# A change to a kernel

A Trainium2 kernel in raw Bass. Each change is traced through the code before it is run; then its result is given, and at the end why.

## The inputs

From the reference program:

~~~python
kernel_name = 'mk_sandwich_d1_jaxref_r4_d12b7d'
~~~

The reference program's inputs, by name, type and shape:

~~~text
L0_attn_query: float32 [8, 1024, 256]
L0_attn_mask: int32 [2, 512]
L0_attn_q_w: float32 [256, 256]
L0_attn_q_b: float32 [256]
L0_attn_k_w: float32 [256, 256]
L0_attn_k_b: float32 [256]
L0_attn_v_w: float32 [256, 256]
L0_attn_v_b: float32 [256]
L0_attn_out_w: float32 [256, 256]
L0_attn_out_b: float32 [256]
L0_ffn_gate_w: float32 [16, 256]
L0_ffn_w_gate: float32 [16, 256, 128]
L0_ffn_w_up: float32 [16, 256, 128]
L0_ffn_w_down: float32 [16, 128, 256]
L0_ffn_sw_gate: float32 [256, 128]
L0_ffn_sw_up: float32 [256, 128]
L0_ffn_sw_down: float32 [128, 256]
~~~

## The kernel

This version passes the check below. Parts that the changes do not touch are left out, as marked.

~~~python
import concourse.bass as bass
from concourse import mybir
from contextlib import ExitStack
BATCHES, SEQ, D = 8, 1024, 256
HEADS = 16
DH = D // HEADS
CH = 128
CHUNKS = SEQ // CH
HALF = SEQ // 2
HC = HALF // CH
KD = D // 128
QUADS = HEADS // 4
STEPS = 2 * QUADS
# ... lines 14 to 19 left out
TOKENS = BATCHES * SEQ
GROUP = 512
GROUPS = TOKENS // GROUP
EPS = 1e-5
RSQRT_SEED = 0x5F3759DF
F32 = mybir.dt.float32
F32R = mybir.dt.float32r
I32 = mybir.dt.int32
ALU = mybir.AluOpType
ACT = mybir.ActivationFunctionType
# ... lines 30 to 53 stand in the diff
def attention_stage(nc, x, x1, wq, wk, wv, wo, biases, ob, ident_dram):
    xv = x.rearrange("(n p) d -> p n d", p=CH)
    x1v = x1.rearrange("(n p) d -> p n d", p=CH)
    ctx = ExitStack()
    with ctx:
        def sb(name, shape, dt=F32):
            return ctx.enter_context(nc.sbuf_tensor(name, shape, dt))
        def pb(name, shape):
            return ctx.enter_context(nc.psum_tensor(name, shape, F32))
        def sem(name):
            return ctx.enter_context(nc.semaphore(name))
        ident = sb("ident", [128, 128])
        w_parts = {n: [sb(f"w{n}_hi", [128, KD, D], F32R), sb(f"w{n}_lo", [128, KD, D], F32R)] for n in "qkvo"}
        bias_raw = sb("bias_raw", [128, 3, KD])
        bias = sb("bias", [128, 3, KD])
        out_bias = sb("out_bias", [128, 2, D])
        x_in = sb("x_in", [128, CHUNKS, D])
        xT = [sb("xT_hi", [128, KD, SEQ], F32R), sb("xT_lo", [128, KD, SEQ], F32R)]
# ... lines 72 to 77 left out
        v_quad = [sb(f"v_quad{q}", [128, CHUNKS, 4 * VW + 16]) for q in range(QUADS)]
        probs = [sb(f"probs{i}", [128, 4, HALF]) for i in range(2)]
        row_max = [sb(f"row_max{f}", [128, 4 * HC]) for f in range(2)]
        shift_row = [sb(f"shift_row{f}", [4 * HC, CH], F32R) for f in range(2)]
        o_sb = sb("o_sb", [128, HALF])
# ... lines 83 to 101 stand in the diff
        o_bank = pb("o_bank", [128, HALF])
        job_bank = pb("job_bank", [128, 512])
        first_bank = [job_bank, o_bank]
        passed = {e: sem(f"passed_{e}") for e in ("dve", "pool", "sp")}
        const_loaded = sem("const_loaded")
        ones_set = sem("ones_set")
        stacks_set = sem("stacks_set")
        bias_set = sem("bias_set")
        weights_split = sem("weights_split")
# ... lines 111 to 118 stand in the diff
        pool_chain = sem("pool_chain")
        x1_stored = sem("x1_stored")
        stack_loaded = [sem(f"stack_loaded{q}") for q in range(QUADS)]
        v_copied = sem("v_copied")
        st_ready = sem("st_ready")
        exp_done = sem("exp_done")
        pv_done = sem("pv_done")
        smax_ready = sem("smax_ready")
        smax_read = sem("smax_read")
        recip_ready = sem("recip_ready")
        shift_loaded = sem("shift_loaded")
        o_stored = sem("o_stored")
# ... lines 131 to 136 stand in the diff
        block = ctx.enter_context(nc.Block())
        @block.sync
        def _(sp):
            sp.dma_start(x_in[:, :, :], xv[:, 0:CHUNKS, :]).then_inc(x_loaded, 16)
# ... lines 141 to 149 left out
            def load_stack(B, q, first):
                m = q // 2
                sp.wait_ge(job_read["QK"], nth("QK", B, 4 * m + 3))
                if not first:
                    sp.wait_ge(st_ready, 4 * (UNITS * (B - 1) + 16 * (q + 1)))
                for j in range(4):
                    h, p, base = 4 * q + j, j // 2, 64 * (j % 2)
                    src = slice(DH * (h % 8), DH * (h % 8) + DH)
                    for rows, pair in ((0, slice(0, 4, 2)), (16, slice(1, 3)), (48, slice(0, 4, 3))):
                        sp.dma_start(qk_stack[q][base + rows:base + rows + DH, p, :, :].bitcast(F32),
                                     qk_parts[src, m, pair, :].bitcast(F32)).then_inc(stack_loaded[q], 16)
                for base in (0, 64):
                    sp.dma_start(qk_stack[q][base + 32:base + 33, :, 0, :].bitcast(F32),
                                 qk_stack[q][base + 33:base + 34, :, 0, :].bitcast(F32)).then_inc(stack_loaded[q], 16)
# ... lines 164 to 170 left out
            def load_residual(B, f):
                wait_apart(sp, x1_stored, 16 * (2 * B + f + 1), passed["sp"])
                sp.dma_start(x_res[:, :, :], xv[:, bass.ds(B * CHUNKS + f * HC, HC), :]).then_inc(res_loaded, 16)
            def store_x1(B, f):
                wait_apart(sp, x1_ready, 2 * B + f + 2, passed["sp"])
                sp.dma_start(x1v[:, bass.ds(B * CHUNKS + f * HC, HC), :], x_res[:, :, :]).then_inc(x1_stored, 16)
# ... lines 177 to 182 left out
            def batch(b, first, last, next_last):
                if not first:
                    load_residual(b - 1, 0)
# ... lines 186 to 195 stand in the diff
                if not last:
# ... lines 197 to 212 stand in the diff
            store_x1(BATCHES - 1, 0)
            load_residual(BATCHES - 1, 1)
            store_x1(BATCHES - 1, 1)
            sp.wait_ge(x1_stored, 16 * (2 * BATCHES + 1))
        @block.tensor
        def _(pe):
            mm = nc.tensor.matmul
            before = []
# ... lines 221 to 242 left out
            def pv(U, S, s, kc):
                q = s // 2
                if kc == 0 and not (isinstance(S, int) and S == 0):
                    pe.wait_ge(o_stored, S)
                pe.wait_ge(exp_done, 4 * U + 4)
                for j in range(4):
# ... lines 249 to 259 stand in the diff
                    for c in range(HC):
                        last = nc.tensor.transpose(job_bank[:, c * CH:(c + 1) * CH],
# ... lines 262 to 276 stand in the diff
                elif kind == "SH":
                    pe.wait_ge(smax_read, 2 * CHUNKS * nth("SH", B, i))
                    last = nc.tensor.transpose(job_bank[0:4 * HC, 0:CH], row_max[i % 2][:, :], ident[:, :])
                elif kind == "OT":
                    pe.wait_ge(o_stored, nth("OT", B, i))
                    for c in range(HC):
                        last = nc.tensor.transpose(job_bank[:, c * CH:(c + 1) * CH], o_sb[:, c * CH:(c + 1) * CH], ident[:, :])
                elif kind == "CT":
                    f, k = i // 2, i % 2
                    pe.wait_ge(job_read["OT"], nth("OT", B, 6 + f))
                    for c in range(HC):
                        last = nc.tensor.transpose(job_bank[:, c * CH:(c + 1) * CH],
# ... lines 289 to 301 stand in the diff
                    pe.wait_ge(weights_split, 9)
                job(kind, 0, i, job_bank=first_bank[n % 2], banks=2)
            pe.wait_ge(job_read["QK"], nth("QK", 0, 7))
            before.clear()
# ... lines 306 to 316 left out
            def batch(b, first, last):
                for u in range(UNITS):
                    s, kc = u // CHUNKS, u % CHUNKS
# ... lines 320 to 341 left out
                    pv(U, S, s, kc)
                    scores(2)
# ... lines 344 to 352 stand in the diff
            for i in range(2):
                job("CT", BATCHES - 1, i)
            for i in range(2):
                job("OP", BATCHES - 1, i)
# ... lines 357 to 361 left out
        def _(act):
            def job(kind, B, i, job_bank=job_bank):
                act.wait_ge(job_ready[kind], nth(kind, B, i))
                if kind == "XT":
                    half, k = i // 2, i % 2
                    if not (isinstance(B, int) and B == 0):
                        act.wait_ge(job_ready["V"], nth("V", B - 1, 3))
                    nc.scalar.activation(xT[0][:, k, half * HALF:(half + 1) * HALF], job_bank[:, :],
                                         ACT.Identity).then_inc(job_hi["XT"], 1)
                elif kind == "QK":
                    m, half, n = i // 4, i // 2 % 2, i % 2
                    if i == 0 and not (isinstance(B, int) and B == 0):
                        act.wait_ge(stack_loaded[3], STACK_INC * B)
                    nc.scalar.activation(compact["qk"[n]][0][:, m, half * HALF:(half + 1) * HALF], job_bank[:, :],
                                         ACT.Identity, bias=bias[:, n, m:m + 1]).then_inc(job_hi["QK"], 1)
                elif kind == "V":
                    if i == 0 and not (isinstance(B, int) and B == 0):
                        act.wait_ge(v_copied, QUADS * B)
                    nc.scalar.activation(v_stage[:, 2 * i:2 * i + 2, :, 0:DH],
                                         job_bank[:, :].rearrange("p (c h d) -> p c h d", c=2, h=HEADS),
                                         ACT.Copy).then_inc(job_read["V"], 1)
                elif kind == "CT":
# ... lines 384 to 389 stand in the diff
            for n, (kind, i) in enumerate(FIRST_JOBS):
                job(kind, 0, i, first_bank[n % 2])
            for i in range(4):
                job("V", 0, i, first_bank[(i + 1) % 2])
            def store_o(S):
                act.wait_ge(pv_done, CHUNKS * S)
                if not (isinstance(S, int) and S == 1):
                    act.wait_ge(job_ready["OT"], S - 1)
                nc.scalar.activation(o_sb[:, :], o_bank[:, :], ACT.Copy).then_inc(o_stored, 1)
            def batch(b, first, last):
                for u in range(UNITS):
                    s, kc = u // CHUNKS, u % CHUNKS
                    U, S = UNITS * b + u, STEPS * b + s
                    for i in range(4):
                        act.wait_ge(st_ready, 4 * U + i + 1)
                        if i == 0 and U >= 2:
                            act.wait_ge(pv_done, U - 1)
                        nc.scalar.activation(probs[kc % 2][:, ORDER[i], :], st_bank[i % RING][:, :],
# ... lines 408 to 470 stand in the diff
                at = HC * (2 * p + e) + c
                v.reduce_max(row_max[s % 2][:, at:at + 1], sm_bank[e][:, :], AX_X).then_inc(smax_read, 1)
            def job(kind, B, i, job_bank=job_bank):
                if kind in ("XT", "QK", "CT"):
                    dve.wait_ge(job_hi[kind], nth(kind, B, i))
                    if kind == "XT":
                        half, k = i // 2, i % 2
                        at = (slice(None), k, slice(half * HALF, (half + 1) * HALF))
                        v.tensor_tensor(xT[1][at], job_bank[:, :], xT[0][at].bitcast(F32),
                                        ALU.subtract).then_inc(job_read[kind], 1)
                    else:
                        if kind == "QK":
                            m, half, n = i // 4, i // 2 % 2, i % 2
                            at = (slice(None), m, slice(half * HALF, (half + 1) * HALF))
                            hi, lo, col = compact["qk"[n]][0][at], compact["qk"[n]][1][at], bias[:, n, m:m + 1]
                        else:
                            k = i % 2
                            hi, lo, col = cT[0][:, k, :], cT[1][:, k, :], bias[:, 2, k:k + 1]
# ... lines 489 to 495 stand in the diff
                    f = i % 2
                    S = STEPS * B + i
                    if not (isinstance(S, int) and S < 2):
                        dve.wait_ge(shift_loaded, 64 * (S - 1))
                    v.tensor_scalar(shift_row[f][:, :], job_bank[0:4 * HC, 0:CH], -1.0, None,
                                    ALU.mult).then_inc(job_read["SH"], 1)
                elif kind == "OT":
                    q, f = i // 2, i % 2
                    S = STEPS * B + i
                    o4 = job_bank[:, :].rearrange("p (c j w) -> p c j w", c=HC, j=4)
                    v.reciprocal(recip[:, :, :, :], o4[:, :, :, DH:DH + 1]).then_inc(recip_ready, 1)
                    if q == 0 and not (isinstance(B, int) and B == 0):
                        dve.wait_ge(job_ready["CT"], nth("CT", B - 1, 2 * f + 1))
                    dve.wait_ge(recip_ready, S + 1)
# ... lines 510 to 528 stand in the diff
            v.tensor_copy(bias[:, 1:3, :], bias_raw[:, 1:3, :]).then_inc(bias_set, 1)
            dve.wait_ge(bias_set, 2)
            dve.wait_ge(weights_split, 1)
            raw = {"q": scaled[:, :, :], "k": w_raw["k"], "v": w_raw["v"], "o": w_raw["o"]}
            for n in "qkvo":
                v.tensor_copy(w_parts[n][0][:, :, :], raw[n]).then_inc(weights_split, 1)
# ... lines 535 to 540 left out
            for S in range(2):
                for kc in range(CHUNKS):
                    reduce(S, S, kc, 1)
                    reduce(S, S, kc, 0)
                if S == 0:
                    job("SH", 0, 0)
            def batch(b, first, last):
                for u in range(UNITS):
# ... lines 549 to 588 stand in the diff
            def set_stacks(q):
                g.memset(v_quad[q][:, :, :], 1.0).then_inc(stacks_set, 1)
# ... lines 591 to 601 stand in the diff
                    wait_apart(pool, pv_done, UNITS * (B - 1) + 16 * (q + 1), passed["pool"])
                g.tensor_copy(v_quad[q][:, :, 0:4 * VW].rearrange("p c (h w) -> p c h w", h=4),
# ... lines 604 to 616 stand in the diff
            for q in range(1, QUADS):
                set_stacks(q)
            wait_apart(pool, stacks_set, 5 * QUADS, passed["pool"])
            for q in range(3):
# ... lines 621 to 639 stand in the diff
    GC = GROUP // CH
    WC = 3 * D
    ctx = ExitStack()
    with ctx:
        def sb(name, shape, dt=F32):
            return ctx.enter_context(nc.sbuf_tensor(name, shape, dt))
        def pb(name, shape):
            return ctx.enter_context(nc.psum_tensor(name, shape, F32))
        def sem(name):
            return ctx.enter_context(nc.semaphore(name))
# ... lines 650 to 657 left out
        x_in = sb("f_x_in", [128, GC, D])
        x_res = sb("f_x_res", [128, GC, D])
        x_sq = sb("x_sq", [128, D])
        xT = [[sb(f"f_xT_hi{i}", [128, KD, GROUP], F32R), sb(f"f_xT_lo{i}", [128, KD, GROUP], F32R)] for i in range(2)]
        stats = sb("f_stats", [128, GC, 6])
        mv = sb("f_mv", [128, GC, 2])
        var, rstd, newton = sb("f_var", [128, GC]), sb("f_rstd", [128, GC]), sb("f_newton", [128, GC])
# ... lines 665 to 685 left out
        job_bank = pb("f_job_bank", [128, 512])
# ... lines 687 to 691 left out
        S = {n: sem(n) for n in names}
        w_loaded = [sem(f"w_loaded{i}") for i in range(2)]
        cb_loaded = [sem(f"cb_loaded{i}") for i in range(4)]
        passed = {e: sem(f"f_passed_{e}") for e in ("dve", "pool", "sp")}
# ... lines 696 to 698 left out
        ROUTE = 1 + 2 * GC + 4
        @block.sync
        def _(sp):
# ... lines 702 to 742 left out
            def group(g, first, last):
                for e in range(EXPERTS):
                    load_cb(g, e)
                    if first and e + INTERLEAVE < ALL_E:
                        load_w(e + INTERLEAVE)
                    if e == 1 and not first:
                        load_res(g - 1)
                    if e == 9 and not last:
                        wait_apart(sp, S["xT_ready"], KD * (g + 2), passed["sp"])
                        if isinstance(g, int):
                            if g + 2 < GROUPS:
                                load_x(g + 2)
                        else:
                            load_x(g + 2)
                    if e == 12 and not first:
# ... lines 758 to 770 stand in the diff
        @block.tensor
        def _(pe):
            mm = nc.tensor.matmul
            before = []
            READ = {"XT": "xT_read", "LG": "lg_read", "CB": "cbT_read", "GT": "gT_read"}
            NTH = {"XT": KD, "LG": 1, "CB": 1, "GT": KD}
            def take_bank(kind, g, i):
                if before:
                    k0, g0, i0 = before.pop()
# ... lines 780 to 843 left out
            def group(g, par, first, last):
                if not first:
                    before.clear()
                    before.append(("CB", g, 0))
                for e in range(ALL_E):
                    if e + 2 < ALL_E:
                        gu(g, par, e + 2, first)
                    elif not last:
                        gu(g + 1, 1 - par, e + 2 - ALL_E, False)
                    if not last and e in (4, 6):
                        xt(g + 1, 1 - par, (e - 4) // 2)
                    if not last and e == 8:
                        lg(g + 1, 1 - par)
# ... lines 857 to 869 stand in the diff
            def split_hi(e):
                act.wait_ge(w_loaded[e % 2], 48 * (e // 2 + 1))
                a_(w[0][:, e, :], w_raw[e % 2][:, :], ACT.Copy).then_inc(S["w_hi_ready"], 1)
            def xt_hi(g, par, k):
                act.wait_ge(S["xT_ready"], KD * g + k + 1)
                if not (isinstance(g, int) and g < 2):
                    act.wait_ge(S["gu_ready"], ALL_E * (g - 1))
                a_(xT[par][0][:, k, :], job_bank[:, :], ACT.Identity).then_inc(S["xT_hi_ready"], 1)
# ... lines 878 to 924 left out
            def group(g, par, first, last):
                for e in range(ALL_E):
                    silu(g, par, e)
                    if e > 0:
                        h_hi(g, par, e - 1)
                    elif not first:
                        h_hi(g - 1, 1 - par, ALL_E - 1)
                    if e == 1 and not first:
                        store_y(g - 1)
                    if first and e + INTERLEAVE < ALL_E:
                        split_hi(e + INTERLEAVE)
                    if not last:
                        if e in (5, 6):
                            squares(g + 1, 2 * (e - 5))
                            squares(g + 1, 2 * (e - 5) + 1)
                        if e in (7, 9):
# ... lines 941 to 953 stand in the diff
        def _(dve):
            v = nc.vector
# ... lines 956 to 959 left out
            def rsqrt_step(n, dst, var_, source, guard, tmp, chain, base):
                if not (isinstance(base, int) and base + n == 0):
                    dve.wait_ge(chain, base + n)
                if n == 0:
                    ins = v.tensor_scalar(var_, source, guard[0], None, guard[1])
                elif n == 1:
                    ins = v.tensor_scalar(dst.bitcast(I32), var_.bitcast(I32), 1, None, ALU.logical_shift_right)
                elif n == 2:
                    ins = v.tensor_scalar(dst.bitcast(I32), dst.bitcast(I32), -1, RSQRT_SEED, ALU.mult, ALU.add)
                elif n % 3 == 0:
                    ins = v.scalar_tensor_tensor(tmp, dst, -0.5, dst, ALU.mult, ALU.mult)
                elif n % 3 == 1:
                    ins = v.tensor_tensor(tmp, tmp, var_, ALU.mult)
                else:
                    ins = v.scalar_tensor_tensor(dst, tmp, 1.5, dst, ALU.add, ALU.mult)
                ins.then_inc(chain, 1)
# ... lines 976 to 1093 left out
            def group(g, par, first, last):
                for e in range(ALL_E):
# ... lines 1096 to 1120 left out
                    if not first:
                        if e == 4:
                            y_stats(g - 1)
# ... lines 1124 to 1136 stand in the diff
                y_rstd(GROUPS - 1, n)
        @block.gpsimd
        def _(pool):
            gp = nc.gpsimd
            def norm_x(g):
                wait_apart(pool, S["ln_chain"], LN * (g + 1), passed["pool"])
# ... lines 1143 to 1145 left out
            def finish(g):
                wait_apart(pool, S["y_chain"], LN * (g + 1), passed["pool"])
                for c in range(GC):
                    gp.tensor_scalar(y[:, c, :], y[:, c, :], mv_y[:, c, 0:1], rstd_y[:, c:c + 1],
                                     ALU.subtract, ALU.mult).then_inc(S["y_normed"], 1)
                wait_apart(pool, S["f_res_loaded"], 16 * (g + 1), passed["pool"])
                wait_apart(pool, S["y_normed"], GC * (g + 1), passed["pool"])
                gp.tensor_tensor(x_res[:, :, :], y[:, :, :], x_res[:, :, :], ALU.add).then_inc(S["out_ready"], 1)
            pool.sem_inc(S["out_ready"], 1)
            norm_x(0)
            def group(g, first, last):
                if not last:
# ... lines 1158 to 1167 stand in the diff
    import concourse.bacc as bacc
    from concourse.bass_utils import run_bass_kernel_spmd
# ... lines 1170 to 1190 left out
~~~

## The check

Each version is built for the chip and then run in the instruction-level simulator with its race detector on. The run must end, and the outputs must be finite and agree with the reference within bounds. A version can fail by a data race, a semaphore race, a deadlock, NaN or inf, wrong values, a read of memory that it has not written, or a refusal by the build. The simulator fills memory that was never written with NaN and refuses most reads of bytes that still belong to an earlier tile.

## Change 1, to the kernel above

~~~diff
--- before.py
+++ after.py
@@ -30,24 +30,28 @@
 AX_X = mybir.AxisListType.X
 PARTS = [(0, 0), (1, 0), (0, 1)]
 JOBS = {
-    0: ("CT", -1, 0), 2: ("OT", -1, 7), 3: ("CT", -1, 1), 5: ("OP", -1, 0), 7: ("OP", -1, 1),
-    11: ("CT", -1, 2), 12: ("CT", -1, 3), 45: ("OP", -1, 2), 46: ("OP", -1, 3),
-    23: ("XT", 1, 0), 24: ("XT", 1, 1), 27: ("XT", 1, 2), 28: ("XT", 1, 3),
-    29: ("QK", 1, 0), 30: ("QK", 1, 1), 31: ("QK", 1, 2), 32: ("QK", 1, 3),
-    35: ("QK", 1, 4), 36: ("QK", 1, 5), 37: ("QK", 1, 6), 38: ("QK", 1, 7),
-    39: ("V", 1, 0), 40: ("V", 1, 1), 43: ("V", 1, 2), 44: ("V", 1, 3),
+    0: ("CT", -1, 0, None), 3: ("CT", -1, 1, None), 11: ("CT", -1, 2, None), 12: ("CT", -1, 3, None),
+    2: ("OT", -1, 7, None),
+    23: ("XT", 1, 0, None), 24: ("XT", 1, 1, None), 27: ("XT", 1, 2, None), 28: ("XT", 1, 3, None),
 }
 for _s in range(STEPS):
-    JOBS[8 * _s + 1] = ("SH", 0, _s + 1)
+    JOBS[8 * _s + 1] = ("SH", 0, _s + 1, None)
     if _s:
-        JOBS[8 * _s + 2] = ("OT", 0, _s - 1)
-X_STATS = {2: 0, 5: 1, 7: 2, 9: 3, 10: 4, 14: 5, 15: 6, 16: 7}
-A_STATS = {29: 0, 30: 1, 47: 2, 48: 3}
-RSTD = {17: ("x", 0), 18: ("x", 3), 19: ("x", 6), 20: ("x", 9),
-        31: ("a0", 0), 32: ("a0", 3), 36: ("a0", 6), 37: ("a0", 9),
-        51: ("a1", 0), 52: ("a1", 3), 53: ("a1", 6), 54: ("a1", 9)}
+        JOBS[8 * _s + 2] = ("OT", 0, _s - 1, None)
+for _kind, _off, _i, _at in (
+        ("OP", -1, 0, (5, 6, 7, 8)), ("OP", -1, 2, (15, 16, 20, 21)),
+        ("QK", 1, 0, (29, 30, 31, 32, 35, 36, 37, 38)), ("V", 1, 0, (39, 40, 43, 44, 45, 46, 47, 48)),
+        ("QK", 1, 4, (51, 52, 53, 54, 55, 56, 59, 60))):
+    for _n, _u in enumerate(_at):
+        JOBS[_u] = (_kind, _off, _i + _n // 2, _n % 2)
+X_STATS = {0: 0, 2: 1, 5: 2, 6: 3, 7: 4, 8: 5, 9: 6, 10: 7}
+A_STATS = {14: (0, 0), 15: (0, 1), 17: (0, 2), 20: (0, 3), 30: (1, 0), 32: (1, 1), 36: (1, 2), 38: (1, 3)}
+SEEDS = {16: "x", 21: "a0", 40: "a1"}
 FIRST_JOBS = [("XT", i) for i in range(4)] + [("QK", i) for i in range(8)]
 PER_BATCH = {"XT": 4, "QK": 8, "V": 4, "SH": 8, "OT": 8, "CT": 4, "OP": 4}
+def skipped(job, first, last):
+    kind, off, i, part = job
+    return off == -1 and first or off == 1 and last or last and kind == "SH" and i == STEPS
 def wait_apart(engine, semaphore, value, passed):
     engine.wait_ge(semaphore, value)
     engine.sem_inc(passed, 1)
@@ -83,19 +87,19 @@
         recip = sb("recip", [128, HC, 4, 1])
         ctx_tok = [sb(f"ctx_tok{f}", [128, HC, D]) for f in range(2)]
         cT = [sb("cT_hi", [128, KD, HALF], F32R), sb("cT_lo", [128, KD, HALF], F32R)]
-        attn_out = sb("attn_out", [128, HC, D])
+        attn_out = [sb(f"attn_out{f}", [128, HC, D]) for f in range(2)]
         x_res = sb("x_res", [128, HC, D])
         stats = sb("stats", [128, CHUNKS, 6])
-        stats_a = sb("stats_a", [128, HC, 6])
-        scaled = sb("scaled", [128, KD, D])
+        stats_a = [sb(f"stats_a{f}", [128, HC, 6]) for f in range(2)]
+        scaled = x_res[:, 0:KD, :]
         mv_x = sb("mv_x", [128, CHUNKS, 2])
-        mv_a = sb("mv_a", [128, HC, 2])
+        mv_a = [sb(f"mv_a{f}", [128, HC, 2]) for f in range(2)]
         rstd_x = sb("rstd_x", [128, CHUNKS])
-        rstd_a = sb("rstd_a", [128, HC])
+        rstd_a = [sb(f"rstd_a{f}", [128, HC]) for f in range(2)]
         newton = sb("newton", [128, CHUNKS])
-        newton_a = sb("newton_a", [128, HC])
+        newton_a = [sb(f"newton_a{f}", [128, HC]) for f in range(2)]
         var_x = sb("var_x", [128, CHUNKS])
-        var_a = sb("var_a", [128, HC])
+        var_a = [sb(f"var_a{f}", [128, HC]) for f in range(2)]
         w_raw = {n: probs[0][:, i, :].rearrange("p (k d) -> p k d", k=KD) for i, n in enumerate("qkvo")}
         st_bank = [pb(f"st_bank{i}", [128, HALF]) for i in range(RING)]
         sm_bank = [pb(f"sm_bank{e}", [128, SEQ]) for e in range(2)]
@@ -111,8 +115,11 @@
         x_loaded = sem("x_loaded")
         x_normed = sem("x_normed")
         mean_x_ready = sem("mean_x_ready")
-        ln_x_chain = sem("ln_x_chain")
-        ln_a_chain = sem("ln_a_chain")
+        stats_x_done = sem("stats_x_done")
+        stats_a_done = sem("stats_a_done")
+        seed_chain = sem("seed_chain")
+        rstd_chain = sem("rstd_chain")
+        op_biased = sem("op_biased")
         mean_a_ready = sem("mean_a_ready")
         res_loaded = sem("res_loaded")
         x1_ready = sem("x1_ready")
@@ -131,6 +138,11 @@
         job_ready = {k: sem(f"{k}_ready") for k in PER_BATCH}
         job_read = {k: sem(f"{k}_read") for k in PER_BATCH}
         job_hi = {k: sem(f"{k}_hi") for k in ("XT", "QK", "CT")}
+        seed_order = [("x", 0), ("x", 1)]
+        for B in range(BATCHES):
+            seed_order += ([("x", B + 2)] if B + 2 < BATCHES else []) + [("a0", B), ("a1", B)]
+        def seed_no(chain, B):
+            return seed_order.index((chain, B))
         def nth(kind, B, i):
             return B * PER_BATCH[kind] + (i + 1)
         STACK_INC = 16 * (4 * 3 + 2)
@@ -186,10 +198,15 @@
                 load_shift(b, 1)
                 if first:
                     sp.wait_ge(stacks_set, 5 * QUADS)
+                else:
+                    load_stack(b, 2, False)
                 load_stack(b, 3, first)
                 load_shift(b, 2)
                 load_shift(b, 3)
                 load_shift(b, 4)
+                if not first:
+                    store_x1(b - 1, 0)
+                    load_residual(b - 1, 1)
                 if not (last or next_last):
                     load_x(b + 2)
                 load_shift(b, 5)
@@ -197,16 +214,12 @@
                     load_stack(b + 1, 0, False)
                 load_shift(b, 6)
                 if not first:
-                    store_x1(b - 1, 0)
-                    load_residual(b - 1, 1)
+                    store_x1(b - 1, 1)
                 if not last:
                     load_stack(b + 1, 1, False)
                 load_shift(b, 7)
                 if not last:
-                    load_stack(b + 1, 2, False)
                     load_shift(b, 8)
-                if not first:
-                    store_x1(b - 1, 1)
             for b in range(BATCHES):
                 batch(b, b == 0, b == BATCHES - 1, b == BATCHES - 2)
             load_residual(BATCHES - 1, 0)
@@ -249,11 +262,13 @@
                     last = mm(o_bank[32 * j:32 * j + 32, :], v_quad[q][:, kc, VW * j:VW * j + 32],
                               probs[0 if kc % 2 == 0 else 1][:, j, :], start=(kc == 0), stop=(kc == CHUNKS - 1))
                 last.then_inc(pv_done, 1)
-            def job(kind, B, i, job_bank=job_bank, banks=1):
-                if len(before) == banks:
-                    k0, B0, i0 = before.pop(0)
-                    pe.wait_ge(job_read[k0], nth(k0, B0, i0))
-                before.append((kind, B, i))
+            def job(kind, B, i, part=None, job_bank=job_bank, banks=1):
+                if part != 1:
+                    if len(before) == banks:
+                        k0, B0, i0 = before.pop(0)
+                        pe.wait_ge(job_read[k0], nth(k0, B0, i0))
+                    before.append((kind, B, i))
+                parts = (0, 1) if part is None else (part,)
                 if kind == "XT":
                     half, k = i // 2, i % 2
                     pe.wait_ge(x_normed, B * CHUNKS + HC * (half + 1))
@@ -262,15 +277,18 @@
                                                    x_in[:, half * HC + c, k * 128:(k + 1) * 128], ident[:, :])
                 elif kind == "QK":
                     m, half, n = i // 4, i // 2 % 2, "qk"[i % 2]
-                    pe.wait_ge(job_read["XT"], nth("XT", B, 2 * half + 1))
+                    if part != 1:
+                        pe.wait_ge(job_read["XT"], nth("XT", B, 2 * half + 1))
+                    for k in parts:
+                        for t, (a, w) in enumerate(PARTS):
+                            last = mm(job_bank[:, :], w_parts[n][w][:, k, m * 128:(m + 1) * 128],
+                                      xT[a][:, k, half * HALF:(half + 1) * HALF],
+                                      start=(k == 0 and t == 0), stop=(k == KD - 1 and t == len(PARTS) - 1))
+                elif kind == "V":
+                    if part != 1:
+                        pe.wait_ge(job_read["XT"], nth("XT", B, 3))
                     steps = [(k, a, w) for k in range(KD) for a, w in PARTS]
-                    for t, (k, a, w) in enumerate(steps):
-                        last = mm(job_bank[:, :], w_parts[n][w][:, k, m * 128:(m + 1) * 128],
-                                  xT[a][:, k, half * HALF:(half + 1) * HALF], start=(t == 0), stop=(t == len(steps) - 1))
-                elif kind == "V":
-                    pe.wait_ge(job_read["XT"], nth("XT", B, 3))
-                    steps = [(k, a, w) for k in range(KD) for a, w in PARTS]
-                    for c in (2 * i, 2 * i + 1):
+                    for c in [2 * i + n for n in parts]:
                         for t, (k, a, w) in enumerate(steps):
                             last = mm(job_bank[:, (c % 2) * D:(c % 2 + 1) * D], xT[a][:, k, c * CH:(c + 1) * CH],
                                       w_parts["v"][w][:, k, :], start=(t == 0), stop=(t == len(steps) - 1))
@@ -289,13 +307,15 @@
                                                    ctx_tok[f][:, c, k * 128:(k + 1) * 128], ident[:, :])
                 else:
                     f, h = i // 2, i % 2
-                    pe.wait_ge(job_read["CT"], nth("CT", B, 2 * f + 1))
+                    if part != 1:
+                        pe.wait_ge(job_read["CT"], nth("CT", B, 2 * f + 1))
                     steps = [(k, a, w) for k in range(KD) for a, w in PARTS]
-                    for c in (2 * h, 2 * h + 1):
+                    for c in [2 * h + n for n in parts]:
                         for t, (k, a, w) in enumerate(steps):
                             last = mm(job_bank[:, (c % 2) * D:(c % 2 + 1) * D], cT[a][:, k, c * CH:(c + 1) * CH],
                                       w_parts["o"][w][:, k, :], start=(t == 0), stop=(t == len(steps) - 1))
-                last.then_inc(job_ready[kind], 1)
+                if part != 0:
+                    last.then_inc(job_ready[kind], 1)
             pe.wait_ge(const_loaded, 16 * 8)
             for n, (kind, i) in enumerate(FIRST_JOBS):
                 if (kind, i) == ("QK", 0):
@@ -344,9 +364,9 @@
                     maximum(0, 0)
                     maximum(0, 1)
                     scores(3)
-                    kind, off, i = JOBS.get(u, ("", 0, 0))
-                    if kind and not (off == -1 and first or off == 1 and last or last and kind == "SH" and i == STEPS):
-                        job(kind, b + off, i)
+                    if u in JOBS and not skipped(JOBS[u], first, last):
+                        kind, off, i, part = JOBS[u]
+                        job(kind, b + off, i, part)
             for b in range(BATCHES):
                 batch(b, b == 0, b == BATCHES - 1)
             job("OT", BATCHES - 1, 7)
@@ -384,6 +404,13 @@
                     k = i % 2
                     nc.scalar.activation(cT[0][:, k, :], job_bank[:, :], ACT.Identity,
                                          bias=bias[:, 2, k:k + 1]).then_inc(job_hi["CT"], 1)
+                elif kind == "OP":
+                    f, h = i // 2, i % 2
+                    if h == 0 and B > 0:
+                        act.wait_ge(x1_ready, 2 * B + f)
+                    nc.scalar.activation(attn_out[f][:, 2 * h:2 * h + 2, :],
+                                         job_bank[:, :].rearrange("p (c d) -> p c d", c=2),
+                                         ACT.Copy).then_inc(job_read["OP"], 1)
             act.wait_ge(weights_split, 9)
             act.wait_ge(bias_set, 2)
             act.wait_ge(ones_set, 1)
@@ -408,63 +435,51 @@
                                              ACT.Exp).then_inc(exp_done, 1)
                     if kc == 0 and not (first and s == 0):
                         store_o(S)
-                    if u - 1 in JOBS:
-                        kind, off, i = JOBS[u - 1]
-                        if kind in ("XT", "QK", "V", "CT") and not (off == -1 and first or off == 1 and last):
+                    if u - 1 in JOBS and not skipped(JOBS[u - 1], first, last):
+                        kind, off, i, part = JOBS[u - 1]
+                        if kind in ("XT", "QK", "V", "CT", "OP") and part != 0:
                             job(kind, b + off, i)
             for b in range(BATCHES):
                 batch(b, b == 0, b == BATCHES - 1)
             store_o(STEPS * BATCHES)
-            for i in range(4):
-                job("CT", BATCHES - 1, i)
+            for f in range(2):
+                for kind in ("CT", "OP"):
+                    for i in (2 * f, 2 * f + 1):
+                        job(kind, BATCHES - 1, i)
         @block.vector
         def _(dve):
             v = nc.vector
-            LN_X = CHUNKS + 12
-            LN_A = HC + 12
-            def rsqrt_step(n, dst, var, mv, tmp, chain, base):
-                if not (isinstance(base, int) and base + n == 0):
-                    dve.wait_ge(chain, base + n)
-                if n == 0:
-                    ins = v.tensor_scalar(var, mv, EPS, None, ALU.add)
-                elif n == 1:
-                    ins = v.tensor_scalar(dst.bitcast(I32), var.bitcast(I32), 1, None, ALU.logical_shift_right)
-                elif n == 2:
-                    ins = v.tensor_scalar(dst.bitcast(I32), dst.bitcast(I32), -1, RSQRT_SEED, ALU.mult, ALU.add)
-                elif n % 3 == 0:
-                    ins = v.scalar_tensor_tensor(tmp, dst, -0.5, dst, ALU.mult, ALU.mult)
-                elif n % 3 == 1:
-                    ins = v.tensor_tensor(tmp, tmp, var, ALU.mult)
-                else:
-                    ins = v.scalar_tensor_tensor(dst, tmp, 1.5, dst, ALU.add, ALU.mult)
-                ins.then_inc(chain, 1)
             def ln_x_stats(B, c):
                 if c == 0:
                     dve.wait_ge(x_loaded, 16 * (B + 1))
-                if not (isinstance(B, int) and B == 0):
-                    dve.wait_ge(x_normed, CHUNKS * B)
-                v.bn_stats(stats[:, c, :], x_in[:, c, :]).then_inc(ln_x_chain, 1)
+                    if B > 0:
+                        dve.wait_ge(x_normed, CHUNKS * B)
+                v.bn_stats(stats[:, c, :], x_in[:, c, :]).then_inc(stats_x_done, 1)
             def ln_x_aggr(B, c):
-                wait_apart(dve, ln_x_chain, LN_X * B + c + 1, passed["dve"])
+                wait_apart(dve, stats_x_done, CHUNKS * B + c + 1, passed["dve"])
                 v.bn_aggr(mv_x[:, c, :], stats[:, c, :]).then_inc(mean_x_ready, 1)
-            def ln_x_rstd(B, n):
-                if n == 0:
-                    dve.wait_ge(mean_x_ready, CHUNKS * (B + 1))
-                rsqrt_step(n, rstd_x[:, :], var_x[:, :], mv_x[:, :, 1], newton[:, :], ln_x_chain, LN_X * B + CHUNKS)
-            def ln_a_stats(B, i):
-                f, h = i // 2, i % 2
-                H = 2 * B + f
-                dve.wait_ge(job_read["OP"], nth("OP", B, i))
-                for c in (2 * h, 2 * h + 1):
-                    v.bn_stats(stats_a[:, c, :], attn_out[:, c, :]).then_inc(ln_a_chain, 1)
-                for c in (2 * h, 2 * h + 1):
-                    wait_apart(dve, ln_a_chain, LN_A * H + c + 1, passed["dve"])
-                    v.bn_aggr(mv_a[:, c, :], stats_a[:, c, :]).then_inc(mean_a_ready, 1)
-            def ln_a_rstd(B, f, n):
-                H = 2 * B + f
-                if n == 0:
-                    dve.wait_ge(mean_a_ready, HC * (H + 1))
-                rsqrt_step(n, rstd_a[:, :], var_a[:, :], mv_a[:, :, 1], newton_a[:, :], ln_a_chain, LN_A * H + HC)
+            def ln_a_stats(B, f, c):
+                wait_apart(dve, op_biased, PER_BATCH["OP"] * B + 2 * f + c // 2 + 1, passed["dve"])
+                if B > 0 and c == 0:
+                    dve.wait_ge(x1_ready, 2 * B + f)
+                v.bn_stats(stats_a[f][:, c, :], attn_out[f][:, c, :]).then_inc(stats_a_done, 1)
+            def ln_a_aggr(B, f, c):
+                wait_apart(dve, stats_a_done, HC * (2 * B + f) + c + 1, passed["dve"])
+                v.bn_aggr(mv_a[f][:, c, :], stats_a[f][:, c, :]).then_inc(mean_a_ready, 1)
+            def seed(n, var, mv, dst):
+                v.tensor_scalar(var, mv, EPS, None, ALU.add).then_inc(seed_chain, 1)
+                dve.wait_ge(seed_chain, 3 * n + 1)
+                v.tensor_scalar(dst.bitcast(I32), var.bitcast(I32), 1, None,
+                                ALU.logical_shift_right).then_inc(seed_chain, 1)
+                dve.wait_ge(seed_chain, 3 * n + 2)
+                v.tensor_scalar(dst.bitcast(I32), dst.bitcast(I32), -1, RSQRT_SEED, ALU.mult,
+                                ALU.add).then_inc(seed_chain, 1)
+            def seed_x(B):
+                dve.wait_ge(mean_x_ready, CHUNKS * (B + 1))
+                seed(seed_no("x", B), var_x[:, :], mv_x[:, :, 1], rstd_x[:, :])
+            def seed_a(B, f):
+                dve.wait_ge(mean_a_ready, HC * (2 * B + f + 1))
+                seed(seed_no(f"a{f}", B), var_a[f][:, :], mv_a[f][:, :, 1], rstd_a[f][:, :])
             def reduce(S, s, kc, e):
                 p, c = kc // HC, kc % HC
                 dve.wait_ge(smax_ready, 2 * (CHUNKS * S + kc) + (1 - e) + 1)
@@ -489,7 +504,7 @@
                         v.scalar_tensor_tensor(lo, job_bank[:, :], col, hi.bitcast(F32), ALU.add,
                                                ALU.subtract).then_inc(job_read[kind], 1)
                     return
-                if kind == "V":
+                if kind in ("V", "OP"):
                     return
                 dve.wait_ge(job_ready[kind], nth(kind, B, i))
                 if kind == "SH":
@@ -510,19 +525,12 @@
                     v.tensor_tensor(ctx_tok[f][:, :, 64 * q:64 * q + 64].rearrange("p c (j w) -> p c j w", j=4),
                                     o4[:, :, :, 0:DH], recip[:, :, :, :].to_broadcast([128, HC, 4, DH]),
                                     ALU.mult).then_inc(job_read["OT"], 1)
-                else:
-                    f, h = i // 2, i % 2
-                    if h == 0:
-                        dve.wait_ge(x1_ready, 2 * B + f + 1)
-                    v.tensor_tensor(attn_out[:, 2 * h:2 * h + 2, :], job_bank[:, :].rearrange("p (c d) -> p c d", c=2),
-                                    out_bias[:, :, :], ALU.add).then_inc(job_read["OP"], 1)
             v.memset(v_stage[:, :, :, :], 1.0).then_inc(ones_set, 1)
             for c in range(CHUNKS):
                 ln_x_stats(0, c)
             for c in range(CHUNKS):
                 ln_x_aggr(0, c)
-            for n in range(12):
-                ln_x_rstd(0, n)
+            seed_x(0)
             dve.wait_ge(const_loaded, 16 * 8)
             v.tensor_scalar(scaled[:, :, :], w_raw["q"], DH ** -0.5, None, ALU.mult).then_inc(weights_split, 1)
             v.tensor_scalar(bias[:, 0, :], bias_raw[:, 0, :], DH ** -0.5, None, ALU.mult).then_inc(bias_set, 1)
@@ -549,40 +557,39 @@
                     s, kc = u // CHUNKS, u % CHUNKS
                     S = STEPS * b + s
                     maxima = s + 2 < STEPS or not last
-                    if u - 1 in JOBS:
-                        kind, off, i = JOBS[u - 1]
-                        if not (off == -1 and first or off == 1 and last or last and kind == "SH" and i == STEPS):
+                    if u - 1 in JOBS and not skipped(JOBS[u - 1], first, last):
+                        kind, off, i, part = JOBS[u - 1]
+                        if part != 0:
                             job(kind, b + off, i)
                     if maxima:
                         reduce(S + 2, (s + 2) % STEPS, kc, 1)
                     if not last and u in X_STATS:
                         ln_x_stats(b + 1, X_STATS[u])
                     if not first and u in A_STATS:
-                        ln_a_stats(b - 1, A_STATS[u])
-                    if u in RSTD:
-                        chain, n0 = RSTD[u]
-                        for n in range(n0, n0 + 3):
-                            if n == n0 + 2 and maxima:
-                                reduce(S + 2, (s + 2) % STEPS, kc, 0)
-                            if chain == "x" and not last:
-                                ln_x_rstd(b + 1, n)
-                            elif chain != "x" and not first:
-                                ln_a_rstd(b - 1, int(chain[1]), n)
-                    elif maxima:
+                        ln_a_stats(b - 1, *A_STATS[u])
+                    if u in SEEDS:
+                        if SEEDS[u] == "x":
+                            if not last:
+                                seed_x(b + 1)
+                        elif not first:
+                            seed_a(b - 1, int(SEEDS[u][1]))
+                    if maxima:
                         reduce(S + 2, (s + 2) % STEPS, kc, 0)
                     if not last and u in X_STATS:
                         ln_x_aggr(b + 1, X_STATS[u])
+                    if not first and u in A_STATS:
+                        ln_a_aggr(b - 1, *A_STATS[u])
             for b in range(BATCHES):
                 batch(b, b == 0, b == BATCHES - 1)
             job("OT", BATCHES - 1, 7)
             for f in range(2):
                 job("CT", BATCHES - 1, 2 * f)
                 job("CT", BATCHES - 1, 2 * f + 1)
-                for i in (2 * f, 2 * f + 1):
-                    job("OP", BATCHES - 1, i)
-                    ln_a_stats(BATCHES - 1, i)
-                for n in range(12):
-                    ln_a_rstd(BATCHES - 1, f, n)
+                for c in range(HC):
+                    ln_a_stats(BATCHES - 1, f, c)
+                for c in range(HC):
+                    ln_a_aggr(BATCHES - 1, f, c)
+                seed_a(BATCHES - 1, f)
         @block.gpsimd
         def _(pool):
             g = nc.gpsimd
@@ -591,11 +598,29 @@
                 for p in range(2):
                     g.memset(q_stack[q][p][:, :].bitcast(F32), 0.0).then_inc(stacks_set, 1)
                     g.memset(k_stack[q][p][:, :].bitcast(F32), 1.0).then_inc(stacks_set, 1)
+            def rsqrt(n, dst, var, tmp):
+                wait_apart(pool, seed_chain, 3 * (n + 1), passed["pool"])
+                for i in range(3):
+                    if i:
+                        pool.wait_ge(rstd_chain, 12 * n + 4 * i)
+                    g.tensor_tensor(tmp, dst, dst, ALU.mult).then_inc(rstd_chain, 1)
+                    pool.wait_ge(rstd_chain, 12 * n + 4 * i + 1)
+                    g.tensor_tensor(tmp, tmp, var, ALU.mult).then_inc(rstd_chain, 1)
+                    pool.wait_ge(rstd_chain, 12 * n + 4 * i + 2)
+                    g.tensor_scalar(tmp, tmp, -0.5, 1.5, ALU.mult, ALU.add).then_inc(rstd_chain, 1)
+                    pool.wait_ge(rstd_chain, 12 * n + 4 * i + 3)
+                    g.tensor_tensor(dst, dst, tmp, ALU.mult).then_inc(rstd_chain, 1)
+                wait_apart(pool, rstd_chain, 12 * (n + 1), passed["pool"])
             def norm_x(B):
-                wait_apart(pool, ln_x_chain, (CHUNKS + 12) * (B + 1), passed["pool"])
+                rsqrt(seed_no("x", B), rstd_x[:, :], var_x[:, :], newton[:, :])
                 for c in range(CHUNKS):
                     g.tensor_scalar(x_in[:, c, :], x_in[:, c, :], mv_x[:, c, 0:1], rstd_x[:, c:c + 1],
                                     ALU.subtract, ALU.mult).then_inc(x_normed, 1)
+            def add_bias(B, f):
+                for h in range(2):
+                    wait_apart(pool, job_read["OP"], nth("OP", B, 2 * f + h), passed["pool"])
+                    at = attn_out[f][:, 2 * h:2 * h + 2, :]
+                    g.tensor_tensor(at, at, out_bias[:, :, :], ALU.add).then_inc(op_biased, 1)
             def copy_v(B, q, first):
                 wait_apart(pool, job_read["V"], nth("V", B, 3), passed["pool"])
                 if not first:
@@ -604,13 +629,13 @@
                               v_stage[:, :, 4 * q:4 * q + 4, :]).then_inc(v_copied, 1)
             def residual(B, f):
                 H = 2 * B + f
-                wait_apart(pool, ln_a_chain, (HC + 12) * (H + 1), passed["pool"])
+                rsqrt(seed_no(f"a{f}", B), rstd_a[f][:, :], var_a[f][:, :], newton_a[f][:, :])
                 for c in range(HC):
-                    g.tensor_scalar(attn_out[:, c, :], attn_out[:, c, :], mv_a[:, c, 0:1], rstd_a[:, c:c + 1],
+                    g.tensor_scalar(attn_out[f][:, c, :], attn_out[f][:, c, :], mv_a[f][:, c, 0:1], rstd_a[f][:, c:c + 1],
                                     ALU.subtract, ALU.mult).then_inc(pool_chain, 1)
                 wait_apart(pool, res_loaded, 16 * (H + 1), passed["pool"])
                 wait_apart(pool, pool_chain, HC * (H + 1), passed["pool"])
-                g.tensor_tensor(x_res[:, :, :], attn_out[:, :, :], x_res[:, :, :], ALU.add).then_inc(x1_ready, 1)
+                g.tensor_tensor(x_res[:, :, :], attn_out[f][:, :, :], x_res[:, :, :], ALU.add).then_inc(x1_ready, 1)
             pool.sem_inc(x1_ready, 1)
             set_stacks(0)
             norm_x(0)
@@ -621,19 +646,22 @@
                 copy_v(0, q, True)
             def batch(b, first, last):
                 copy_v(b, 3, first)
+                if not first:
+                    add_bias(b - 1, 0)
                 if not last:
                     norm_x(b + 1)
                 if not first:
                     residual(b - 1, 0)
+                    add_bias(b - 1, 1)
+                    residual(b - 1, 1)
                 if not last:
                     for q in range(3):
                         copy_v(b + 1, q, False)
-                if not first:
-                    residual(b - 1, 1)
             for b in range(BATCHES):
                 batch(b, b == 0, b == BATCHES - 1)
-            residual(BATCHES - 1, 0)
-            residual(BATCHES - 1, 1)
+            for f in range(2):
+                add_bias(BATCHES - 1, f)
+                residual(BATCHES - 1, f)
 def expert_stage(nc, x1, out, comb_dram, gate_w, w_gate, w_up, w_down, sw_gate, sw_up, sw_down, ident_dram):
     x1v = x1.rearrange("(n p) d -> p n d", p=CH)
     outv = out.rearrange("(n p) d -> p n d", p=CH)
@@ -758,13 +786,8 @@
                         store_out(g - 1)
                 if not last:
                     store_comb(g + 1)
-            group(0, True, False)
-            with sp.Fori(1, GROUPS - 3, 2) as g:
-                group(g, False, False)
-                group(g + 1, False, False)
-            group(GROUPS - 3, False, False)
-            group(GROUPS - 2, False, False)
-            group(GROUPS - 1, False, True)
+            for g in range(GROUPS):
+                group(g, g == 0, g == GROUPS - 1)
             load_res(GROUPS - 1)
             store_out(GROUPS - 1)
             sp.wait_ge(S["out_stored"], 16 * (GROUPS + 1))
@@ -857,13 +880,8 @@
                     down(g, par, e)
                     if not last and e == 13:
                         cbt(g + 1)
-            group(0, 0, True, False)
-            with pe.Fori(1, GROUPS - 3, 2) as g:
-                group(g, 1, False, False)
-                group(g + 1, 0, False, False)
-            group(GROUPS - 3, 1, False, False)
-            group(GROUPS - 2, 0, False, False)
-            group(GROUPS - 1, 1, False, True)
+            for g in range(GROUPS):
+                group(g, g % 2, g == 0, g == GROUPS - 1)
         @block.scalar
         def _(act):
             a_ = nc.scalar.activation
@@ -941,13 +959,8 @@
                             xt_hi(g + 1, 1 - par, (e - 7) // 2)
                         if e == 12:
                             tanh(g + 1)
-            group(0, 0, True, False)
-            with act.Fori(1, GROUPS - 3, 2) as g:
-                group(g, 1, False, False)
-                group(g + 1, 0, False, False)
-            group(GROUPS - 3, 1, False, False)
-            group(GROUPS - 2, 0, False, False)
-            group(GROUPS - 1, 1, False, True)
+            for g in range(GROUPS):
+                group(g, g % 2, g == 0, g == GROUPS - 1)
             h_hi(GROUPS - 1, 1, ALL_E - 1)
             store_y(GROUPS - 1)
         @block.vector
@@ -1124,13 +1137,8 @@
                         if e in (4, 5, 6):
                             for n in range(4):
                                 y_rstd(g - 1, 4 * (e - 4) + n)
-            group(0, 0, True, False)
-            with dve.Fori(1, GROUPS - 3, 2) as g:
-                group(g, 1, False, False)
-                group(g + 1, 0, False, False)
-            group(GROUPS - 3, 1, False, False)
-            group(GROUPS - 2, 0, False, False)
-            group(GROUPS - 1, 1, False, True)
+            for g in range(GROUPS):
+                group(g, g % 2, g == 0, g == GROUPS - 1)
             h_lo(GROUPS - 1, 1, ALL_E - 1)
             y_stats(GROUPS - 1)
             for n in range(12):
@@ -1158,10 +1166,8 @@
                     norm_x(g + 1)
                 if not first:
                     finish(g - 1)
-            group(0, True, False)
-            with pool.Fori(1, GROUPS - 1) as g:
-                group(g, False, False)
-            group(GROUPS - 1, False, True)
+            for g in range(GROUPS):
+                group(g, g == 0, g == GROUPS - 1)
             finish(GROUPS - 1)
 def kernel(**inputs):
     import numpy as np
~~~

### Trace

1. Hunks in order.
- Tables: `JOBS` entries become 4-tuples with a part; new `X_STATS`, `A_STATS`, `SEEDS`, `skipped`.
- Buffers: `attn_out`, `stats_a`, `mv_a`, `rstd_a`, `newton_a`, `var_a` doubled by `f`; `scaled` becomes a view of `x_res`.
- Semaphores: two chains go; `stats_x_done`, `stats_a_done`, `seed_chain`, `rstd_chain`, `op_biased` arrive; `seed_order` added.
- SP: `load_stack(b, 2)` moves from the end of batch b-1 into batch b; the x1 stores move earlier.
- PE: `job` takes `part`; QK splits by k, V and OP by c.
- ACT: evacuates OP into `attn_out[f]`.
- DVE: OP add removed, Newton steps cut to a three-op `seed`.
- Pool: `rsqrt` and `add_bias` added, `batch` reordered.
- Expert stage: five `Fori` loops unrolled in Python.

2. Do any units collide in `JOBS`? SH takes 1, 9, 17, ..., 57; OT takes 2, 10, 18, ..., 58; CT 0, 3, 11, 12; XT 23, 24, 27, 28; OP 5-8 and 15, 16, 20, 21; QK 29-32, 35-38; V 39, 40, 43-48; late QK 51-56, 59, 60. No unit repeats. The pairs are (5,6), (7,8), (15,16), (20,21), (29,30), ..., (59,60), and no other job falls inside a pair. So `job_bank` is not retaken between part 0 and part 1.

3. Split accumulation. QK opens with `start=(k == 0 and t == 0)` and closes at k=1. Other matmuls between the parts go to other banks, and the Trainium skill limits a `first_mm` clear to the output's bank and quadrants. V and OP run whole groups per c, so the second start clears bits of a finished group. Only part 1 increments `job_ready`, and ACT and DVE act only when `part != 0`. `before` is appended once per job.

4. xT reuse. QK 4..7 of b+1 now read xT after V, yet beside its own `job_ready["XT"]` ACT's XT waits only `job_ready["V"]`. Could XT(b+2) overwrite xT too early? ACT ran QK 7 at u=61 behind `act.wait_ge(job_ready[kind], ...)`, before XT at u=24 of the next batch. DVE's lo write follows `job_hi`. Covered by that wait.

5. Stack order. `load_stack(b, 2)` waits QK count 8b+8, reached at unit 60 of batch b-1, and `st_ready` 4*(64(b-1)+48). SP issues it after `load_shift(b, 1)`, near unit 1; quad 2 is first needed by maxima for step 4, at unit 16. ACT's QK i=0 waits only `stack_loaded[3]`, and DMA completion is not FIFO. That QK writes m=0; m=1, which stack 2 reads, is rewritten from unit 52 on, after PE has run quad 2's scores. PE's wait on `stack_loaded[2]` is in a left-out line; the printed counts are consistent with it.

6. SP cycle? `store_x1(b-1, 0)` follows `load_shift(b, 4)`, whose SH is at unit 25. It needs residual(b-1, 0), which needs seed a0 at DVE unit 21 and `res_loaded`, issued at the batch's start. `store_x1(b-1, 1)` follows `load_shift(b, 6)` (unit 41) and needs seed a1 at unit 40. Neither residual depends on a later SP instruction. Residual H leaves `x1_ready` at H+2 (the initial `sem_inc` gives 1), and the store waits 2B+f+2: equal. Load H waits `x1_stored` 16(H+1), met by store H-1 at 16(H+1), so `x_res` is not overwritten while being stored.

7. Seed numbering. DVE order: x0, x1 (batch 0), then x2, a0(0), a1(0) in batch 1, ..., a0(6), a1(6) in batch 7, a0(7), a1(7) at the tail. `seed_order` gives the same list, dropping x when B+2 = 8. Pool runs norm_x(0), norm_x(1), then norm_x(b+1), residual(b-1, 0), residual(b-1, 1): the same order. `rsqrt` waits 3(n+1) on `seed_chain`, all increments coming from one in-order engine; its 12 steps wait 12n+1, +2, +3, +4, and so on, one at a time. The arithmetic is y*(1.5 - 0.5*y*y*var), and EPS is already in var.

8. Overwrites of the statistics. `mv_x`, `var_x`, `rstd_x`: at c=0 DVE waits `x_normed` 8B, so norm_x(B-1) has finished; later c follow in program order. The f buffers: `dve.wait_ge(x1_ready, 2 * B + f)` is reached by residual(B-1, f), H=2B-2+f, and its final op follows `pool_chain` HC*(H+1). ACT's OP waits the same value before writing `attn_out[f]` at h=0. For B=0 there is no earlier user.

9. Bias path. `job_read["OP"]` nth 4B+2f+h+1 goes from ACT to Pool; `op_biased` 4B+2f+c//2+1 goes to DVE. Batch b: ACT copies at units 7 and 9, Pool adds after `copy_v(b, 3)`, DVE waits at 14. For f=1: copies at 17 and 22, Pool adds after residual(b-1, 0), DVE waits at 30. Seed x at 16 precedes XT at 23, and `add_bias(b-1, 0)` ahead of norm_x needs nothing later than unit 9. No cycle. Pool's first read of `out_bias` follows PE's `const_loaded` wait through `job_ready`, ACT and `job_read`. `at` and `out_bias` are both [128, 2, 256] in SBUF; GpSimd touches no PSUM here.

10. cT. CT 2 at unit 11 rewrites cT after OP 1 (unit 8) has read it: ACT ran OP 1 behind `job_ready["OP"]` at unit 9. In the tail ACT runs CT 0,1, OP 0,1, CT 2,3, OP 2,3; PE prints the first half of that order and the rest is left out. Pool's tail alternates add_bias and residual, matching DVE.

11. `scaled` over `x_res`. [128, 2, 256] fits in [128, 4, 256]. It is written and read only in the weight split; the first load into `x_res` comes in SP's batch 1, after QK reads that follow `weights_split`. Ordered.

12. Early stats. `X_STATS` at unit 0 needs load_x(b+1): for b≥1 it is issued in batch b-1. For b=0 the load does not stand in the printed `batch`, so it is in left-out preamble lines. Aggr counts 8B+c+1 and HC*(2B+f)+c+1 follow the order of issue.

13. Space. The second `attn_out` adds 4096 bytes, `scaled` frees 2048, and the small doubles add 96+32+16+16+16 = 176: net +2224 bytes per partition. Lines 72-77 hide the large stacks, so the total cannot be formed. Semaphores rise by three; the full count is partly unseen.

14. Unrolled groups. Old parities were g=1→1, g+1=2→0, ..., 13→1, 14→0, 15→1; `g % 2` agrees. `load_x(g + 2)` is bounded by `g + 2 < GROUPS` for ints. PE's `before.clear()` at each later group sets the same state. PE's preamble V calls are left out; the printed call passes `job_bank=` by keyword, which the new signature accepts.

15. Weighing. Every count traced meets its producer. The riskiest new access is ACT's OP write into `attn_out[f]` while the previous residual may still read it; `act.wait_ge(x1_ready, 2 * B + f)` closes it. What remains is the unseen SBUF total and the left-out call lines. The forecast is a pass.

Verdict before the run: it passes the check (chance of passing: 79 in 100).

### Result

The version passed the check. It also gave the right result on a Trainium2 chip.

## Why change 1 passed

A near version deadlocked:

~~~text
DeadlockException: Deadlock detected!
simulate(): machine quiescent with 16 timeline(s) still parked — deadlock:
  Core 0: DVE waits for an instruction of its own.
  Core 0: DVE is stuck at I-19387 (TensorScalarPtr, kernel.py:469): seed_chain (Sem113) is 7 and must be >= 13. DVE I-19387 (TensorScalarPtr, kernel.py:469) would add 1, but DVE is stuck at it; 64 more instructions would add to it.
  Core 0: PL is stuck at I-22460 (EventSemaphore, just before kernel.py:603): seed_chain (Sem113) is 7 and must be >= 15. DVE I-19387 (TensorScalarPtr, kernel.py:469) wo
~~~

From that version to this one:

~~~diff
--- before.py
+++ after.py
@@ -139,6 +139,9 @@
         job_read = {k: sem(f"{k}_read") for k in PER_BATCH}
         job_hi = {k: sem(f"{k}_hi") for k in ("XT", "QK", "CT")}
+        seed_order = [("x", 0), ("x", 1)]
+        for B in range(BATCHES):
+            seed_order += ([("x", B + 2)] if B + 2 < BATCHES else []) + [("a0", B), ("a1", B)]
         def seed_no(chain, B):
-            return 3 * B - 2 if chain == "x" and B else 0 if chain == "x" else 3 * B + 2 if chain == "a0" else 3 * B + 3
+            return seed_order.index((chain, B))
         def nth(kind, B, i):
             return B * PER_BATCH[kind] + (i + 1)
~~~

It holds because each seed's number equals its place in DVE's issue order. `seed` waits `3 * n + 1` and `3 * n + 2`, and Pool's `rsqrt` waits `3 * (n + 1)`, all on the cumulative `seed_chain`. An n that is too large makes DVE wait on increments that stand behind its own stuck instruction.

Under the printed `batch`, DVE seeds x0, x1, x2, a0(0), a1(0), x3, and so on. `seed_order.index((chain, B))` reproduces this: x2 is 2, a0(0) is 3, a1(0) is 4.

The near version's formula gives x2 the number 3*2-2 = 4. Seeds x0 and x1 leave the count at 6, and x2's first op makes it 7. The next op then waits 3*4+1 = 13, and Pool waits 15: exactly the message's 7, 13 and 15. Twenty-four seeds make 72 increments; after 7, the stuck one plus 64 remain, as the message counts. The same formula gives a0(0) 2 and a1(0) 3, also wrong; that part is not run, since x2 stops first.

The rule comes from the code and the message: a counted wait must not exceed what earlier instructions can supply. The pass, also on the chip, agrees.

The trace in hindsight. Step 7 decided it: it lists DVE's order and matches it with `seed_order`. Its "dropping x when B+2 = 8" is incomplete: B+2 is 8 or 9, so x is dropped for both B=6 and B=7. Step 5's "reached at unit 60 of batch b-1" is false: PE issues the last part there, but DVE adds `job_read["QK"]` in its unit 61. Step 5's "rewritten from unit 52 on" is early in the same way: PE issues QK 4's last part in unit 52, and ACT rewrites m=1 in its unit 53. None of these alters the outcome.

Step 15 ranks `attn_out[f]` riskiest, while the near version broke at the numbering.

Steps 5, 10, 12, 13 and 14 lean on left-out lines, and step 6 on an unprinted initial 16 in `x1_stored`. The result settles the space and call-signature doubts for this build.

To carry over. Where several chains share one cumulative semaphore and waits use a computed sequence number, list the producer's real issue order through the first, a middle and the last batch and compare each number with it.
